# A change to a kernel

A Trainium2 kernel in raw Bass. Each change is traced through the code before it is run; then its result is given, and at the end why.

## The inputs

From the reference program:

~~~python
kernel_name = 'mk_early_fusion_embed_d1_tok_img1024_r4_794f15'
~~~

The reference program's inputs, by name, type and shape:

~~~text
x: float32 [16, 3, 96, 96]
x_txt: int32 [16, 32]
L0_tok_W: float32 [256, 768]
L0_tok_b: float32 [256]
L0_txt_weight_l: float32 [32000, 128]
L0_txt_weight_r: float32 [128, 256]
L0_attn_W_q: float32 [256, 1024]
L0_attn_W_k: float32 [256, 1024]
L0_attn_W_v: float32 [256, 1024]
L0_attn_W_gate: float32 [256, 1024]
L0_attn_b_gate: float32 [1024]
L0_attn_W_o: float32 [1024, 256]
L0_ffn_Wg: float32 [256, 8]
L0_ffn_W1: float32 [8, 256, 512]
L0_ffn_b1: float32 [8, 512]
L0_ffn_W2: float32 [8, 512, 256]
L0_ffn_b2: float32 [8, 256]
~~~

## The kernel

This version passes the check below. Parts that the changes do not touch are left out, as marked.

~~~python
from contextlib import ExitStack
import numpy as np
import concourse.bass as bass
from concourse import mybir
F32 = mybir.dt.float32
F32R = mybir.dt.float32r
I32 = mybir.dt.int32
U32 = mybir.dt.uint32
ALU = mybir.AluOpType
ACT = mybir.ActivationFunctionType
AX_X = mybir.AxisListType.X
P = 128
B, NP, NT = 16, 36, 32
T = NP + NT
TOK = B * T
D, PD = 256, 768
KE = 128
VOCAB = 32000
H, DK = 16, 64
HP = H // 2
E, FH = 8, 512
DC, PC, FC = D // P, PD // P, FH // P
HALF = TOK // 2
GB = 4
G = B // GB
GT = GB * T
# ... lines 27 to 35 left out
VT = -(-TOK // P)
VC = -(-VT // 2)
VTAIL = TOK - (VT - 1) * P
IT = HP // 2
def score_parts(g):
    end, at, parts = GT * (g + 1), 0, []
    for r, t0 in ((2 * g, GT * g), (2 * g + 1, P * (2 * g + 1)), (2 * g + 2, P * (2 * g + 2))):
# ... lines 43 to 49 left out
WF = DC * FH
EP = 3
RT = -(-TOK // P)
DUP = RT * P - TOK
PICKS = 2
# ... lines 55 to 62 stand in the diff
UNROLL = 2 * XG
assert (NB - 6) % UNROLL == 0
EARLY_W = 6
def build(nc, x_idx, patches, w_tok, b_tok, w_l, w_r, w_attn, w_v, w_o, w_gate, w_1, w_2, b_1, b_2, out, xrows, yrows):
    with ExitStack() as ctx:
        def sem(name):
            return ctx.enter_context(nc.semaphore(name))
        cursor = [16512]
        def sb(name, shape, dt=F32, at=None):
            c = cursor if at is None else at
            t = nc.alloc_sbuf_tensor_at(name, shape, dt, offset=c[0])
            c[0] += -(-int(np.prod(shape[1:])) * 4 // 32) * 32
            assert c[0] <= nc.sbuf_usable_end
            return t
        hT = sb("hT", [P, DC, TOK])
# ... lines 78 to 81 left out
        oT = sb("oT", [P, HP, TOK])
        wo = sb("wo", [P, HP, D])
# ... lines 84 to 86 left out
        ident = sb("ident", [P, P])
        mean_w = sb("mean_w", [P, P])
        ones = sb("ones", [P, 1])
        eps = sb("eps", [P, 1])
# ... lines 91 to 93 left out
        ok_col = sb("ok_col", [P, 1])
# ... lines 95 to 117 stand in the diff
        idx_u = sb("idx_u", [P, G], U32)
# ... lines 119 to 145 left out
        over = [start_w]
        w1 = sb("w1", [P, E, WF], at=over)
        w1lo = nc.alloc_sbuf_tensor_at("w1lo", [P, E, WF], F32R, offset=start_w)
        assert EARLY_W * WF * 4 <= start - start_w
        yin = nc.alloc_sbuf_tensor_at("yin", [P, PICKS, RT, D], F32, offset=start_w)
# ... lines 151 to 153 left out
        b2 = sb("b2", [P, E, D], at=over)
# ... lines 155 to 175 stand in the diff
        token = sb("token", [P, NB], at=over)
        spare = sb("spare", [P, NB], at=over)
        gather_u = sb("gather_u", [P, NB], U32, at=over)
        scatter_u = sb("scatter_u", [P, NB], U32, at=over)
        passed = sb("passed", [P, NB, E], at=over)
# ... lines 181 to 190 left out
        xc = sb("xc", [P, 2, DC, HALF])
        over = [start]
# ... lines 193 to 199 left out
        ps = ctx.enter_context(nc.psum_tensor("ps", [P, 8, 512], F32))
# ... lines 201 to 207 left out
        def squares(c):
            return oT[:, DC * c:DC * (c + 1), 0:HALF]
        def rstd(c):
# ... lines 211 to 226 stand in the diff
        s_const = sem("s_const")
        s_gt_mm, s_gt = sem("s_gt_mm"), sem("s_gt")
        s_patch_mm, s_text_mm, s_emb, s_txt = sem("s_patch_mm"), sem("s_text_mm"), sem("s_emb"), sem("s_txt")
        s_mean, s_xc, s_sq, s_var, s_std = sem("s_mean"), sem("s_xc"), sem("s_sq"), sem("s_var"), sem("s_std")
        s_rstd, s_xn, s_xnhi, s_xnlo = sem("s_rstd"), sem("s_xn"), sem("s_xnhi"), sem("s_xnlo")
        s_wload = [sem("s_wload0"), sem("s_wload1")]
        s_whi, s_wlo = sem("s_whi"), sem("s_wlo")
        s_proj, s_exp, s_u, s_scan, s_ku = sem("s_proj"), sem("s_exp"), sem("s_u"), sem("s_scan"), sem("s_ku")
        s_uok, s_qraw, s_a, s_qa = sem("s_uok"), sem("s_qraw"), sem("s_a"), sem("s_qa")
# ... lines 236 to 248 stand in the diff
        s_tx, s_xt, s_up, s_hb, s_th, s_hr, s_dn, s_yb = (
            sem(n) for n in ("s_tx", "s_xt", "s_up", "s_hb", "s_th", "s_hr", "s_dn", "s_yb"))
        s_gw, s_gset, s_gproj, s_gread, s_gterm, s_gbc, s_gdone = (
            sem(n) for n in ("s_gw", "s_gset", "s_gproj", "s_gread", "s_gterm", "s_gbc", "s_gdone"))
        s_link, s_link2, s_first, s_causal = sem("s_link"), sem("s_link2"), sem("s_first"), sem("s_causal")
        block = ctx.enter_context(nc.Block())
        def early(n, count):
            return isinstance(n, int) and n < count
# ... lines 257 to 267 left out
        def _(sp):
# ... lines 269 to 288 left out
            for hp in range(1, HP):
# ... lines 290 to 295 left out
                if hp <= EARLY_W:
                    sp.dma_start(w1[:, hp - 1], w_1[:, hp - 1]).then_inc(s_w1, 16)
            sp.wait_ge(s_ok, 1)
            in_range = sp.value_load(ok_sum[0:1, 0:1], min_val=0, max_val=P)
            with sp.If(in_range < P):
                with sp.Fori(0, HP) as hp:
                    sp.wait_ge(s_gdone, hp + 1)
                    sp.dma_start(gw[:], w_attn[bass.ds(hp, 1)].rearrange("o p n -> (o p) n")
# ... lines 304 to 321 stand in the diff
                for i in range(PICKS):
                    at = i * TOK + min(r0 * P, TOK - P)
                    sp.dma_start(yin[:, i, r0:r1],
# ... lines 325 to 342 left out
        def _(pe):
# ... lines 344 to 381 left out
            def keep_warm(n, bank):
                for _ in range(n):
                    pe.matmul(ps[:, bank, :], mean_w[:], first[:, 0:512], start=True, stop=True)
# ... lines 385 to 409 left out
            def value_tiles(j, bank):
                for q in range(2 if j < VC - 1 else 1):
                    r = 2 * j + q
                    w = P if r < VT - 1 else VTAIL
                    tok = slice(r * P, r * P + w)
# ... lines 415 to 420 left out
            def values(k, j):
                pe.wait_ge(s_wvlo, k + 1)
                pe.wait_ge(s_vev, VC * k + j)
                value_tiles(j, 6)
# ... lines 425 to 435 stand in the diff
                        k = slice(DK * h, DK * (h + 1))
                        last = pe.matmul(ps[:, bank + h, at:at + t1 - t0], kU[par][k, r * P:(r + 1) * P],
                                         qA[par][k, t0:t1], start=True, stop=True)
                last.then_inc(s_pmm, 1)
            def mix(a, par, g, bank=7):
                pe.wait_ge(s_p, 4 * a + g + 1)
                pe.wait_ge(s_vev, VC * (a // 2) + g + 2)
                if early(a, HP) and a == HP - 1 and g:
                    pe.wait_ge(s_o, 4 * a + g - 1)
                elif not (early(a, 1) and g == 0):
                    pe.wait_ge(s_o, 4 * a + g)
                new = GT * g
                for r, t0, t1, at in PARTS[g]:
                    for lo, hi in ((t0, min(new, t1)), (max(new, t0), t1)):
                        for h in range(2 if lo < hi else 0):
                            last = pe.matmul(ps[DK * h:DK * (h + 1), bank, lo - GT * g:hi - GT * g],
                                             vt[(a // 2) % 2][:, r, par * P + DK * h:par * P + DK * (h + 1)],
                                             pb[g % 2][:, h, at + lo - t0:at + hi - t0],
                                             start=r == 2 * g, stop=r == 2 * g + 2)
                    new = max(new, t1)
                last.then_inc(s_omm, 1)
# ... lines 457 to 499 left out
            pe.wait_ge(s_const, 6)
# ... lines 501 to 504 left out
            for hp in range(1, HP):
# ... lines 506 to 518 stand in the diff
                    pe.wait_ge(s_gdone, hp + 1)
# ... lines 520 to 535 left out
                        last.then_inc(s_gbc, 1)
# ... lines 537 to 616 stand in the diff
                pe.wait_ge(s_gx[buf], count)
                if not early(b, 2):
# ... lines 619 to 655 left out
            def block_step(b, par, buf=None, count=None):
                up(b + 1, 1 - par)
# ... lines 658 to 696 stand in the diff
            up(1, 1)
# ... lines 698 to 712 left out
        def _(act):
# ... lines 714 to 767 left out
            def evacuate_o(a, g, bank=7):
                act.wait_ge(s_omm, 4 * a + g + 1)
                act.activation(oT[:, a, g * GT:(g + 1) * GT], ps[:, bank, 0:GT], ACT.Copy
                               ).then_inc(s_o, 1)
# ... lines 772 to 816 left out
            for hp in range(1, HP):
                if hp == 1 or (hp % 2 == 0 and hp // 2 + 1 < IT):
                    split_values(hp // 2 + 1)
# ... lines 820 to 826 stand in the diff
                    act.wait_ge(s_gdone, hp + 1)
                    act.activation(bneg[0][:], gw[:, WA:WA + 1], ACT.Copy, scale=-1.0).then_inc(s_gset, 1)
# ... lines 829 to 833 left out
            act.wait_ge(s_ok, 1)
# ... lines 835 to 852 stand in the diff
                act.wait_ge(s_th, b + 1)
                if not early(b, 2):
                    act.wait_ge(s_dn, b - 1)
                for j in range(FC):
                    col = b1[:, bass.ds(e, 1), j:j + 1].rearrange("p o n -> p (o n)")
                    last = act.activation(hr[par][:, j * P:(j + 1) * P], ps[:, 3 + par, j * P:(j + 1) * P], ACT.Relu,
# ... lines 859 to 892 stand in the diff
            relu(1, 1)
# ... lines 894 to 899 left out
        def _(dve):
            links = [0]
            def link(ins):
                links[0] += 1
                ins.then_inc(s_link, 1)
                dve.wait_ge(s_link, links[0])
# ... lines 906 to 963 left out
            def mask(a, g, bank=4):
                dve.wait_ge(s_pmm, 4 * a + g + 1)
                if not (early(a, 1) and g < 2):
                    dve.wait_ge(s_omm, 4 * a + g - 1)
                keep = causal[:, PAT[g]:PAT[g] + PW[g]].bitcast(U32).unsqueeze(1).to_broadcast([P, 2, PW[g]])
                dve.tensor_tensor(pb[g % 2][:, :, 0:PW[g]].bitcast(U32), ps[:, bank:bank + 2, 0:PW[g]].bitcast(U32), keep,
                                  ALU.bitwise_and).then_inc(s_p, 1)
# ... lines 971 to 1001 left out
            for hp in range(1, HP):
                pair_step(hp, hp % 2)
# ... lines 1004 to 1012 stand in the diff
                dve.wait_ge(s_qa, 2 * HP)
                dve.tensor_tensor(gx[:], xnhi[:].bitcast(F32), xnlo[:].bitcast(F32), ALU.add)
# ... lines 1015 to 1048 left out
            in_range = dve.value_load(ok_sum[0:1, 0:1], min_val=0, max_val=P)
# ... lines 1050 to 1157 stand in the diff
                    dve.wait_ge(s_up, b - 1)
                dve.tensor_copy(xthi[par][:], ps[:, 7 * par, 0:D]).then_inc(s_xthi, 1)
# ... lines 1160 to 1182 left out
            dve.wait_ge(s_owner, 1)
# ... lines 1184 to 1187 left out
            copy_h(1, 1)
# ... lines 1189 to 1194 stand in the diff
            add_b2(NB - 1, 1)
            dve.wait_ge(s_share, 1)
# ... lines 1197 to 1207 stand in the diff
        def _(pool):
            pool.memset(ident[:], 0.0).then_inc(s_const, 1)
            pool.memset(mean_w[:], 1.0 / D).then_inc(s_const, 1)
            pool.memset(eps[:], LN_EPS).then_inc(s_const, 1)
            pool.memset(ones[:], 1.0).then_inc(s_const, 1)
            pool.wait_ge(s_const, 4)
# ... lines 1214 to 1264 left out
            for hp in range(1, HP):
                if hp % 2 == 0 and hp // 2 + 1 < IT:
                    split_values(hp // 2 + 1)
                pair_step(hp, hp % 2, tail=hp == HP - 1)
# ... lines 1269 to 1311 stand in the diff
                                        out_offset=bass.IndirectOffsetOnAxis(ap=scatter_u[:, b:b + 1], axis=0),
# ... lines 1313 to 1319 stand in the diff
            for b in range(NB):
                if b + XG + 2 < NB:
                    gather(b + XG + 2)
                scatter(b)
def kernel(x, x_txt, L0_tok_W, L0_tok_b, L0_txt_weight_l, L0_txt_weight_r, L0_attn_W_q, L0_attn_W_k, L0_attn_W_v,
# ... lines 1325 to 1330 left out
    def rows(w, n):
        w = a(w)
        return w.reshape(n, P, w.shape[-1]).transpose(1, 0, 2)
# ... lines 1334 to 1352 left out
    nc = bacc.Bacc("TRN2", target_bir_lowering=False, num_devices=1)
# ... lines 1354 to 1360 stand in the diff
    return got.reshape(B, T, D)
~~~

## The check

Each version is built for the chip and then run in the instruction-level simulator with its race detector on. The run must end, and the outputs must be finite and agree with the reference within bounds. A version can fail by a data race, a semaphore race, a deadlock, NaN or inf, wrong values, a read of memory that it has not written, or a refusal by the build. The simulator fills memory that was never written with NaN and refuses most reads of bytes that still belong to an earlier tile. The race detector takes semaphore waits and drains, with what follows from them, as order. Queue order serves between TensorE's matmuls and transposes, except in the row-tile case below; on another engine it does not order a compute instruction's write after an earlier compute instruction's read, whatever the distance. It also counts as data races, when nothing orders them, two engines on one PSUM bank and 32-partition quadrant, reads included; two matmuls from different row tiles of one tiling mode into one bank and quadrant; and two Pool instructions in which different Q7 cores both read or both write the same 16 partitions, the cores being counted from each operand's start partition. A wait on an engine's compute instruction covers its earlier compute instructions. Most reads of SBUF or PSUM bytes last written under another tensor's name are refused, padding included.

## Change 1, to the kernel above

~~~diff
--- before.py
+++ after.py
@@ -55,8 +55,7 @@
 A = PICKS * RT
 NB = (PICKS * TOK - E) // P + E
 BN = -(-TOK // P)
-XQ = -(-HALF // P)
-XTAIL = HALF - (XQ - 1) * P
+OPB = (0, 1, 2, 3, 5)
 XG = 3
 NY = 4
 COMB = ((0, 3), (3, 6), (6, 8), (8, 9))
@@ -95,23 +94,24 @@
         ok_sum = sb("ok_sum", [1, 1], I32)
         b1 = sb("b1", [P, E, FC])
         wg = sb("wg", [P, DC, E])
-        tri = sb("tri", [P, P])
-        expert_no = sb("expert_no", [P, PICKS, RT, E])
-        seg = sb("seg", [P, E, A])
+        tri = sb("tri", [P, P], F32R)
+        ones_m = sb("ones_m", [P, P], F32R)
+        expert_no = sb("expert_no", [P, RT, PICKS, E])
         steps = sb("steps", [P, E, BN])
         block_start = sb("block_start", [P, NB])
         block_no = sb("block_no", [P, NB, E])
         place = sb("place", [P, P])
-        row_no = sb("row_no", [P, PICKS, RT])
+        row_no = sb("row_no", [P, RT, PICKS])
         ones_e = sb("ones_e", [P, E])
         spare_no = sb("spare_no", [P, NB])
-        lgT = sb("lgT", [E, TOK])
-        lg = sb("lg", [P, RT, E])
+        top = sb("top", [P, RT, E])
+        topi = sb("topi", [P, RT, E], U32)
+        low = sb("low", [P, RT, E])
         pr = sb("pr", [P, RT, E])
-        top = sb("top", [P, RT, 8])
-        topi = sb("topi", [P, RT, 8], U32)
-        topf = sb("topf", [P, RT, 8])
-        rs = sb("rs", [P, 3, RT])
+        rs = sb("rs", [P, 2, RT])
+        share = sb("share", [P, RT, PICKS])
+        blocks = sb("blocks", [P, 1 + E])
+        before = sb("before", [P, E])
         idx_i = sb("idx_i", [P, G], I32)
         idx_f = sb("idx_f", [P, G])
         idx_n = sb("idx_n", [P, G])
@@ -155,21 +155,22 @@
         hrow = sb("hrow", [P, RT, D], at=over)
         cursor[0] = max(cursor[0], over[0])
         over = [at_xn]
-        xrow = sb("xrow", [P, 2, XQ, D], at=over)
+        xrow = sb("xrow", [P, RT, D], at=over)
+        xT = [sb(f"xT{i}", [P, D], at=over) for i in range(2)]
+        pick = sb("pick", [P, RT, PICKS, E], F32R, at=over)
+        spread = [sb(f"spread{i}", [P, 6], at=over) for i in range(2)]
+        moments = sb("moments", [P, RT, 2], at=over)
+        std = sb("std", [P, RT], at=over)
+        rstd_r = sb("rstd_r", [P, RT], at=over)
         assert over[0] <= start_o
         over = [start_o]
-        share = sb("share", [P, PICKS, RT], at=over)
-        pick = sb("pick", [P, PICKS, RT, E], at=over)
-        total = sb("total", [P, E, A], at=over)
-        upto = sb("upto", [P, E, A], at=over)
         more = sb("more", [P, E, BN], at=over)
-        blocks = sb("blocks", [P, 3, E], at=over)
         pos_e = sb("pos_e", [P, A, E], at=over)
         pos = sb("pos", [P, A], at=over)
         pos_i = sb("pos_i", [P, A], I32, at=over)
         place_of = sb("place_of", [P, A], at=over)
+        place_i = sb("place_i", [P, A], I32, at=over)
         border = sb("border", [P, A], at=over)
-        in_block = sb("in_block", [P, A, NB], at=over)
         at_place = sb("at_place", [P, A, P], F32R, at=over)
         entry = sb("entry", [P, A, NB], F32R, at=over)
         table = sb("table", [P, NB], at=over)
@@ -211,16 +212,10 @@
             return oT[:, 2 * DC + c, 0:HALF]
         def deviation_at(c):
             return oT[:, 2 * DC + 2 + c, 0:HALF]
-        def squares_of(g):
-            return oT[:, DC * (g % 2):DC * (g % 2 + 1), 0:GT]
-        def rstd_of(g):
-            return oT[:, 2 * DC + g % 2, 0:GT]
-        def centred(g):
-            return xc[:, g // 2, :, (g % 2) * GT:(g % 2 + 1) * GT]
-        def std_of(g):
-            return oT[:, 2 * DC + 2 + g % 2, 0:GT]
-        def group(t, g):
-            return t[:, :, g * GT:(g + 1) * GT]
+        def token0(r):
+            return min(r * P, TOK - P)
+        def last_group(r):
+            return (token0(r) + P - 1) // GT
         s_idx_in, s_idx, s_gath = sem("s_idx_in"), sem("s_idx"), sem("s_gath")
         s_emb_in = [sem(f"s_emb_in{i}") for i in range(EP + 1)]
         s_wr, s_wo, s_wg = sem("s_wr"), sem("s_wo"), sem("s_wg")
@@ -236,13 +231,14 @@
         s_vmm, s_vev, s_pmm, s_p, s_omm, s_o = (sem(n) for n in ("s_vmm", "s_vev", "s_pmm", "s_p", "s_omm", "s_o"))
         s_wv, s_wvhi, s_wvlo = sem("s_wv"), sem("s_wvhi"), sem("s_wvlo")
         s_okcol, s_okmm, s_ok, s_way = sem("s_okcol"), sem("s_okmm"), sem("s_ok"), sem("s_way")
-        s_womm, s_h2 = sem("s_womm"), sem("s_h2")
-        s_rows_mm, s_rows, s_xrows, s_out = sem("s_rows_mm"), sem("s_rows"), sem("s_xrows"), sem("s_out")
+        s_op, s_mom, s_std2, s_norm, s_hrow = (sem(n) for n in ("s_op", "s_mom", "s_std2", "s_norm", "s_hrow"))
+        s_turn, s_xT, s_lgmm, s_pick, s_count = (sem(n) for n in ("s_turn", "s_xT", "s_lgmm", "s_pick", "s_count"))
+        s_xrows, s_out = sem("s_xrows"), sem("s_out")
         s_yin, s_comb = [sem(f"s_yin{i}") for i in range(len(COMB))], sem("s_comb")
         s_scat = [sem(f"s_scat{i}") for i in range(NY)]
-        s_lgmm, s_lgt, s_lgtok, s_prob, s_exps = (sem(n) for n in ("s_lgmm", "s_lgt", "s_lgtok", "s_prob", "s_exps"))
-        s_pick, s_count, s_share, s_off, s_place, s_entry, s_tabmm, s_owner, s_tab = (
-            sem(n) for n in ("s_pick", "s_count", "s_share", "s_off", "s_place", "s_entry", "s_tabmm", "s_owner", "s_tab"))
+        s_prob, s_exps, s_share, s_place, s_tabmm, s_owner, s_tab = (
+            sem(n) for n in ("s_prob", "s_exps", "s_share", "s_place", "s_tabmm", "s_owner", "s_tab"))
+        s_w1late = sem("s_w1late")
         s_w1, s_w2, s_bias, s_w1hi, s_w1lo, s_xthi = (
             sem(n) for n in ("s_w1", "s_w2", "s_bias", "s_w1hi", "s_w1lo", "s_xthi"))
         s_gx = [sem(f"s_gx{i}") for i in range(XG)]
@@ -304,18 +300,16 @@
                                  ).then_inc(s_gw, 16)
             sp.wait_ge(s_way, 1)
             sp.wait_ge(s_o, 4 * HP)
-            sp.dma_start(w1[:, EARLY_W:], w_1[:, EARLY_W:]).then_inc(s_w1, 16)
+            sp.dma_start(w1[:, EARLY_W:], w_1[:, EARLY_W:]).then_inc(s_w1late, 16)
             sp.dma_start(w2[:], w_2).then_inc(s_w2, 16)
             sp.dma_start(b2[:], b_2.to_broadcast([P, E * D])).then_inc(s_bias, 16)
-            def rows(dram, t, c, done):
-                at = c * HALF
-                sp.dma_start(dram[at:at + (XQ - 1) * P].rearrange("(q p) d -> p q d", p=P), t[:, c, 0:XQ - 1]
-                             ).then_inc(done, 16)
-                sp.dma_start(dram[at + (XQ - 1) * P:at + HALF], t[0:XTAIL, c, XQ - 1]).then_inc(done, 16)
-            for c in range(2):
-                sp.wait_ge(s_rows, 3 + c)
-                rows(xrows, xrow, c, s_xrows)
-            sp.wait_ge(s_xrows, 64)
+            for r in range(RT):
+                sp.wait_ge(s_norm, r + 1)
+                p0 = DUP if r == RT - 1 else 0
+                for i in range(PICKS):
+                    at = i * TOK + token0(r)
+                    sp.dma_start(xrows[at + p0:at + P], xrow[p0:P, r]).then_inc(s_xrows, 16)
+            sp.wait_ge(s_xrows, 16 * PICKS * RT)
             for i in range(NY):
                 sp.wait_ge(s_scat[i], 16 * len(range(i, NB, NY)))
             for n, (r0, r1) in enumerate(COMB):
@@ -425,11 +419,7 @@
             def pair_scores(a, par, g, bank=4):
                 pe.wait_ge(s_qa, 2 * a + 1 + g // 2)
                 pe.wait_ge(s_ku, 2 * a + 2)
-                if early(a, HP) and a == HP - 1 and g:
-                    pe.wait_ge(s_p, 4 * a + g - 1)
-                    pe.wait_ge(s_o, 4 * a)
-                    pe.wait_ge(s_vev, VC * IT)
-                elif not (early(a, 1) and g == 0):
+                if not (early(a, 1) and g == 0):
                     pe.wait_ge(s_p, 4 * a + g)
                 for r, t0, t1, at in PARTS[g]:
                     for h in range(2):
@@ -506,13 +496,37 @@
                 pair_step(hp)
             mix(HP - 2, 0, G - 1)
             pe.wait_ge(s_okcol, 1)
+            pe.wait_ge(s_vev, VC * IT)
+            pe.matmul(ps[0:1, 6, 0:1], ok_col[:, 0:1], ones[:, 0:1], start=True, stop=True).then_inc(s_okmm, 1)
+            def out_part(r, a0, a1):
+                tok, bank = slice(token0(r), token0(r) + P), OPB[r % len(OPB)]
+                if a0 == 0:
+                    if r >= len(OPB):
+                        pe.wait_ge(s_norm, r - len(OPB) + 1)
+                        pe.wait_ge(s_hrow, r - len(OPB) + 1)
+                    for m in range(DC):
+                        pe.matmul(ps[:, bank, m * P:(m + 1) * P], hT[:, m, tok], ident[:], start=(m == 0), stop=False)
+                for a in range(a0, a1):
+                    last = pe.matmul(ps[:, bank, 0:D], oT[:, a, tok], wo[:, a, :], start=False, stop=(a == HP - 1))
+                if a1 == HP:
+                    last.then_inc(s_op, 1)
+            pe.wait_ge(s_wo, 16)
             pe.wait_ge(s_qraw, 2 * HP)
-            pe.matmul(ps[0:1, 0, 0:1], ok_col[:, 0:1], ones[:, 0:1], start=True, stop=True).then_inc(s_okmm, 1)
-            for g in range(G):
-                pair_scores(HP - 1, 1, g, bank=4 + 2 * (g % 2))
-                if g:
-                    mix(HP - 1, 1, g - 1, bank=3 - (g - 1) % 2)
-            mix(HP - 1, 1, G - 1, bank=3 - (G - 1) % 2)
+            pe.wait_ge(s_o, 4 * (HP - 2) + 2)
+            out_part(0, 0, HP - 1)
+            pair_scores(HP - 1, 1, 0)
+            out_part(1, 0, HP - 1)
+            mix(HP - 1, 1, 0, bank=6)
+            pair_scores(HP - 1, 1, 1)
+            out_part(2, 0, 4)
+            mix(HP - 1, 1, 1, bank=7)
+            pair_scores(HP - 1, 1, 2)
+            out_part(2, 4, HP - 1)
+            out_part(3, 0, 2)
+            mix(HP - 1, 1, 2, bank=6)
+            pair_scores(HP - 1, 1, 3)
+            out_part(3, 2, HP - 1)
+            mix(HP - 1, 1, 3, bank=7)
             def general():
                 with pe.Fori(0, HP) as hp:
                     pe.wait_ge(s_gw, 16 * hp + 16)
@@ -537,80 +551,90 @@
             pe.wait_ge(s_ok, 1)
             in_range = pe.value_load(ok_sum[0:1, 0:1], min_val=0, max_val=P)
             with pe.If(in_range < P):
+                for r in range(4):
+                    tok = slice(token0(r), token0(r) + P)
+                    pe.matmul(ps[:, OPB[r], 0:D], oT[:, 0, tok], wo[:, 0, :], start=False, stop=True)
                 general()
-            def out_projection(g, m):
-                if g >= 2:
-                    pe.wait_ge(s_h2, 2 * (g - 2) + m + 1)
-                if m == 0 and g == 1:
-                    pe.wait_ge(s_o, 4 * HP)
-                for a in range(HP):
-                    last = pe.matmul(ps[:, 2 * (g % 2) + m, 0:GT], wo[:, a, m * P:(m + 1) * P],
-                                     oT[:, a, g * GT:(g + 1) * GT], start=(a == 0), stop=(a == HP - 1))
-                last.then_inc(s_womm, 1)
-            def mean_of(g):
-                pe.wait_ge(s_h2, 2 * (g + 1))
-                if g >= 2:
-                    pe.wait_ge(s_std, 2 + g - 1)
+                pe.wait_ge(s_way, 1)
+                for r in range(4):
+                    out_part(r, 0, HP - 1)
+            def turn(r):
+                pe.wait_ge(s_norm, r + 1)
+                if r >= 1:
+                    pe.wait_ge(s_xT, r)
                 for m in range(DC):
-                    last = pe.matmul(ps[:, 4 + g % 2, 0:GT], mean_w[:], group(hT, g)[:, m, :],
-                                     start=(m == 0), stop=(m == DC - 1))
-                last.then_inc(s_mean, 1)
-            def variance_of(g):
-                pe.wait_ge(s_sq, 2 + g + 1)
+                    o = m * P
+                    last = pe.transpose(ps[:, 4, o:o + P], xrow[:, r, m * P:(m + 1) * P], ident[:])
+                last.then_inc(s_turn, 1)
+            def logits(r):
+                pe.wait_ge(s_xT, r + 1)
+                if r >= 1:
+                    pe.wait_ge(s_pick, r)
                 for m in range(DC):
-                    last = pe.matmul(ps[:, 4 + g % 2, 0:GT], mean_w[:], squares_of(g)[:, m, :],
-                                     start=(m == 0), stop=(m == DC - 1))
-                last.then_inc(s_var, 1)
-            def logits(g):
-                pe.wait_ge(s_xn, 2 + g + 1)
-                if g >= 2:
-                    pe.wait_ge(s_lgt, g - 1)
-                for m in range(DC):
-                    last = pe.matmul(ps[0:E, 6 + g % 2, 0:GT], wg[:, m, :], centred(g)[:, m, :],
+                    last = pe.matmul(ps[:, 6, r * E:(r + 1) * E], xT[r % 2][:, m * P:(m + 1) * P], wg[:, m, :],
                                      start=(m == 0), stop=(m == DC - 1))
                 last.then_inc(s_lgmm, 1)
-            pe.wait_ge(s_wo, 16)
+            def count(r):
+                pe.wait_ge(s_pick, r + 1)
+                def add(matrix, i, n, lo, start=False, stop=False):
+                    moved = pick[:, r, i:i + n] if lo <= 2 * r + i else pick[:, r, i:i + 1].to_broadcast([P, n, E])
+                    return pe.matmul(ps[:, 7, lo * E:(lo + n) * E], matrix[:], moved, start=start, stop=stop)
+                if r == 0:
+                    add(tri, 0, 1, 0, start=True)
+                add(ones_m, 0, A - 2 * r, 2 * r + 1)
+                add(ones_m, 1, A - 2 * r - 1, 2 * r + 2)
+                if r == 0:
+                    last = add(tri, 1, 1, 1)
+                else:
+                    last = add(tri, 0, 2, 2 * r, stop=(r == RT - 1))
+                last.then_inc(s_count, 1)
             pe.wait_ge(s_wg, 16)
-            pe.wait_ge(s_o, 4 * (HP - 1) + 1)
+            pe.wait_ge(s_const, 7)
+            pe.wait_ge(s_o, 4 * HP)
             pe.wait_ge(s_p, 4 * HP)
             pe.wait_ge(s_way, 1)
-            out_projection(0, 0)
-            out_projection(0, 1)
-            out_projection(1, 0)
-            mean_of(0)
-            out_projection(1, 1)
-            variance_of(0)
-            out_projection(2, 0)
-            mean_of(1)
-            out_projection(2, 1)
-            variance_of(1)
-            out_projection(3, 0)
-            mean_of(2)
+            half_a = HP // 2
+            for r in range(4):
+                out_part(r, HP - 1, HP)
+            out_part(4, 0, half_a)
+            turn(0)
+            out_part(4, half_a, HP)
+            turn(1)
+            out_part(5, 0, half_a)
             logits(0)
-            out_projection(3, 1)
-            variance_of(2)
-            mean_of(3)
+            turn(2)
+            out_part(5, half_a, HP)
             logits(1)
-            def turn_rows(c, banks3):
-                for q in range(XQ):
-                    w = P if q < XQ - 1 else XTAIL
-                    for m in range(DC):
-                        o = (q % 2) * D + m * P
-                        last = pe.transpose(ps[0:w, banks3[q // 2], o:o + P], xc[:, c, m, q * P:q * P + w], ident[:])
-                last.then_inc(s_rows_mm, 1)
-            def turn_stream(r0, r1):
-                for r in range(r0, r1):
-                    t0 = min(r * P, TOK - P)
-                    for m in range(DC):
-                        o = ((r - r0) % 2) * D + m * P
-                        last = pe.transpose(ps[:, (r - r0) // 2, o:o + P], hT[:, m, t0:t0 + P], ident[:])
-                last.then_inc(s_rows_mm, 1)
-            def turn_logits():
-                pe.wait_ge(s_lgt, G)
-                for r in range(RT):
-                    t0 = min(r * P, TOK - P)
-                    last = pe.transpose(ps[:, 4, r * E:(r + 1) * E], lgT[:, t0:t0 + P], ident[0:E, 0:E])
-                last.then_inc(s_lgtok, 1)
+            turn(3)
+            out_part(6, 0, half_a)
+            logits(2)
+            count(0)
+            out_part(6, half_a, HP)
+            logits(3)
+            count(1)
+            turn(4)
+            out_part(7, 0, half_a)
+            count(2)
+            out_part(7, half_a, HP)
+            count(3)
+            logits(4)
+            turn(5)
+            out_part(8, 0, half_a)
+            count(4)
+            out_part(8, half_a, HP)
+            logits(5)
+            turn(6)
+            count(5)
+            turn(7)
+            logits(6)
+            pe.wait_ge(s_hrow, 6)
+            keep_warm(1, 0)
+            turn(8)
+            count(6)
+            logits(7)
+            logits(8)
+            count(7)
+            count(8)
             def turn_x(b, par, buf=None, count=None):
                 if isinstance(b, int):
                     buf, count = b % XG, 16 * (b // XG + 1)
@@ -658,39 +682,16 @@
                 turn_x(b + 2, par, buf, count)
                 turn_h(b, par)
                 down(b - 1, 1 - par)
-            pe.wait_ge(s_h2, 2 * G)
-            turn_stream(0, 5)
-            variance_of(3)
-            logits(2)
-            logits(3)
-            pe.wait_ge(s_std, 2 + G - 1)
-            turn_logits()
-            pe.wait_ge(s_rows, 1)
-            turn_stream(5, RT)
-            pe.wait_ge(s_lgt, G)
-            turn_rows(0, (6, 7, 3))
-            pe.wait_ge(s_rows, 2)
-            turn_rows(1, (0, 1, 2))
-            pe.wait_ge(s_const, 7)
-            pe.wait_ge(s_pick, 1)
-            picks = pick[:].rearrange("p i r e -> p (i r e)")
-            pe.wait_ge(s_prob, 1)
-            pe.matmul(ps[:, 4, 0:A * E], tri[:], picks, start=True, stop=True)
-            pe.wait_ge(s_std, 2 + G)
-            pe.matmul(ps[:, 5, 0:A * E], mean_w[:], picks, start=True, stop=True).then_inc(s_count, 1)
-            pe.wait_ge(s_rows, 3)
-            keep_warm(7, 3)
+            keep_warm(3, 0)
             for a in range(A):
-                if a % RT == 0:
-                    pe.wait_ge(s_place, a // RT + 1)
-                    pe.wait_ge(s_entry, a // RT + 1)
+                pe.wait_ge(s_place, a + 1)
                 last = pe.matmul(ps[:, 6, 0:NB], at_place[:, a, :], entry[:, a], start=(a == 0), stop=(a == A - 1))
             last.then_inc(s_tabmm, 1)
-            keep_warm(5, 3)
+            keep_warm(5, 0)
             pe.wait_ge(s_owner, 1)
             pe.wait_ge(s_w1lo, E)
             pe.wait_ge(s_w2, 16)
-            pe.wait_ge(s_rows, 4)
+            pe.wait_ge(s_hrow, RT)
             turn_x(0, 0)
             turn_x(1, 1)
             up(0, 0)
@@ -820,7 +821,7 @@
                 pair_step(hp)
             evacuate_o(HP - 2, G - 1)
             for g in range(G):
-                evacuate_o(HP - 1, g, bank=3 - g % 2)
+                evacuate_o(HP - 1, g, bank=6 + g % 2)
             def general():
                 with act.Fori(0, HP) as hp:
                     act.wait_ge(s_gw, 16 * hp + 16)
@@ -835,18 +836,6 @@
             in_range = act.value_load(ok_sum[0:1, 0:1], min_val=0, max_val=P)
             with act.If(in_range < P):
                 general()
-            def rows(n, c, banks3, tail):
-                act.wait_ge(s_rows_mm, n + 1)
-                act.activation(xrow[:, c, 0:4].rearrange("p (a q) d -> p a (q d)", a=2),
-                               ps[:, banks3:banks3 + 2, :], ACT.Copy)
-                act.activation(xrow[0:XTAIL, c, 4], ps[0:XTAIL, tail, 0:D], ACT.Copy).then_inc(s_rows, 1)
-            def stream_rows(n, r0, r1):
-                act.wait_ge(s_rows_mm, n + 1)
-                last = act.activation(hrow[:, r0:r0 + 4].rearrange("p (a q) d -> p a (q d)", a=2),
-                                      ps[:, 0:2, :], ACT.Copy)
-                if r1 > r0 + 4:
-                    last = act.activation(hrow[:, r0 + 4], ps[:, 2, 0:D], ACT.Copy)
-                last.then_inc(s_rows, 1)
             def relu(b, par):
                 at = owner_i[0:1, b:b + 1] if isinstance(b, int) else owner_i[0:1, bass.ds(b, 1)]
                 e = act.value_load(at, min_val=0, max_val=E - 1)
@@ -859,34 +848,37 @@
                                           bias=col)
                 last.then_inc(s_hr, 1)
             load_table(ACT.Sqrt)
-            def square_of(g):
-                act.wait_ge(s_xc, 2 + g + 1)
-                act.activation(squares_of(g), centred(g), ACT.Square).then_inc(s_sq, 1)
-            def deviation_of(g):
-                act.wait_ge(s_var, 2 + g + 1)
-                act.activation(std_of(g), ps[:, 4 + g % 2, 0:GT], ACT.Sqrt, bias=eps[:]).then_inc(s_std, 1)
-            def copy_logits(g):
-                act.wait_ge(s_lgmm, g + 1)
-                act.activation(lgT[:, g * GT:(g + 1) * GT], ps[0:E, 6 + g % 2, 0:GT], ACT.Copy).then_inc(s_lgt, 1)
-            square_of(0)
-            deviation_of(0)
-            square_of(1)
-            deviation_of(1)
-            square_of(2)
-            copy_logits(0)
-            deviation_of(2)
-            square_of(3)
-            copy_logits(1)
-            stream_rows(0, 0, 5)
-            deviation_of(3)
+            def deviation_of(r):
+                act.wait_ge(s_mom, r + 1)
+                act.activation(std[:, r:r + 1], moments[:, r, 1:2], ACT.Sqrt, bias=eps[:]).then_inc(s_std2, 1)
+            def keep_row(r):
+                act.wait_ge(s_op, r + 1)
+                act.activation(hrow[:, r], ps[:, OPB[r % len(OPB)], 0:D], ACT.Copy).then_inc(s_hrow, 1)
+            def keep_turned(r):
+                act.wait_ge(s_turn, r + 1)
+                if r >= 2:
+                    act.wait_ge(s_lgmm, r - 1)
+                act.activation(xT[r % 2][:], ps[:, 4, 0:D], ACT.Copy).then_inc(s_xT, 1)
+            for r in range(4):
+                deviation_of(r)
+                keep_row(r)
+            keep_turned(0)
+            keep_turned(1)
+            deviation_of(4)
+            keep_row(4)
+            keep_turned(2)
+            keep_turned(3)
+            for r in range(5, RT):
+                deviation_of(r)
+                if r < RT - 1:
+                    keep_turned(r - 1)
+                    keep_row(r)
+            for r in range(RT - 2, RT):
+                keep_turned(r)
+            keep_row(RT - 1)
             load_table(ACT.Exp)
-            copy_logits(2)
-            copy_logits(3)
             act.wait_ge(s_prob, 1)
-            act.activation(pr[:], lg[:], ACT.Exp).then_inc(s_exps, 1)
-            stream_rows(1, 5, RT)
-            rows(2, 0, 6, 3)
-            rows(3, 1, 0, 2)
+            act.activation(pr[:], low[:], ACT.Exp).then_inc(s_exps, 1)
             act.wait_ge(s_owner, 1)
             act.wait_ge(s_bias, 32)
             relu(0, 0)
@@ -1004,9 +996,9 @@
             dve.wait_ge(s_uok, HP + 1)
             dve.tensor_reduce(ok_col[:], u_ok[:], AX_X, ALU.min).then_inc(s_okcol, 1)
             dve.wait_ge(s_okmm, 1)
-            dve.tensor_copy(ok_sum[:], ps[0:1, 0, 0:1]).then_inc(s_ok, 1)
+            dve.tensor_copy(ok_sum[:], ps[0:1, 6, 0:1]).then_inc(s_ok, 1)
             for g in range(G):
-                mask(HP - 1, g, bank=4 + 2 * (g % 2))
+                mask(HP - 1, g)
             dve.wait_ge(s_ok, 1)
             def general():
                 dve.wait_ge(s_o, 4 * HP)
@@ -1050,108 +1042,90 @@
             with dve.If(in_range < P):
                 general()
             dve.drain().then_inc(s_way, 1)
-            def residual(g, m):
-                dve.wait_ge(s_womm, 2 * g + m + 1)
-                dve.tensor_tensor(group(hT, g)[:, m, :], group(hT, g)[:, m, :], ps[:, 2 * (g % 2) + m, 0:GT], ALU.add
-                                  ).then_inc(s_h2, 1)
-            def centre_of(g):
-                dve.wait_ge(s_mean, 2 + g + 1)
-                dve.wait_ge(s_h2, 2 * (g + 1))
-                dve.tensor_tensor(centred(g), group(hT, g),
-                                  ps[:, 4 + g % 2, 0:GT].unsqueeze(1).to_broadcast([P, DC, GT]), ALU.subtract
-                                  ).then_inc(s_xc, 1)
-            def normalise_of(g):
-                dve.wait_ge(s_std, 2 + g + 1)
-                dve.reciprocal(rstd_of(g), std_of(g)).then_inc(s_rstd, 1)
-                dve.wait_ge(s_rstd, 2 + g + 1)
-                dve.wait_ge(s_sq, 2 + g + 1)
-                dve.tensor_tensor(centred(g), centred(g), rstd_of(g).unsqueeze(1).to_broadcast([P, DC, GT]), ALU.mult
-                                  ).then_inc(s_xn, 1)
-            residual(0, 0)
-            residual(0, 1)
-            residual(1, 0)
-            centre_of(0)
-            residual(1, 1)
+            def take_moments(r):
+                dve.wait_ge(s_op, r + 1)
+                link(dve.bn_stats(spread[r % 2][:], ps[:, OPB[r % len(OPB)], 0:D]))
+                dve.bn_aggr(moments[:, r], spread[r % 2][:]).then_inc(s_mom, 1)
+            def normalise_of(r):
+                dve.wait_ge(s_std2, r + 1)
+                link(dve.reciprocal(rstd_r[:, r:r + 1], std[:, r:r + 1]))
+                dve.wait_ge(s_mom, r + 1)
+                dve.tensor_scalar(xrow[:, r], ps[:, OPB[r % len(OPB)], 0:D], moments[:, r, 0:1], rstd_r[:, r:r + 1],
+                                  ALU.subtract, ALU.mult).then_inc(s_norm, 1)
+            def choose(r):
+                dve.wait_ge(s_lgmm, r + 1)
+                logits = ps[:, 6, r * E:(r + 1) * E]
+                link(dve.max(top[:, r, :], logits))
+                link(dve.max_index(topi[:, r, :], top[:, r, :], logits))
+                dve.tensor_tensor(pick[:, r], expert_no[:, r],
+                                  topi[:, r, 0:PICKS].unsqueeze(2).to_broadcast([P, PICKS, E]), ALU.is_equal
+                                  ).then_inc(s_pick, 1)
+            dve.wait_ge(s_const, 7)
+            take_moments(0)
+            take_moments(1)
             normalise_of(0)
-            residual(2, 0)
-            centre_of(1)
-            residual(2, 1)
+            take_moments(2)
             normalise_of(1)
-            residual(3, 0)
-            centre_of(2)
-            residual(3, 1)
-            centre_of(3)
+            take_moments(3)
             normalise_of(2)
             normalise_of(3)
-            def wide(t):
-                return t.unsqueeze(2).to_broadcast([P, RT, E])
-            logits = ps[:, 4, 0:RT * E].rearrange("p (r e) -> p r e", e=E)
-            dve.wait_ge(s_const, 7)
-            dve.wait_ge(s_lgtok, 1)
-            link(dve.tensor_reduce(rs[:, 0, :], logits, AX_X, ALU.max))
-            dve.tensor_tensor(lg[:], logits, wide(rs[:, 0, :]), ALU.subtract).then_inc(s_prob, 1)
-            dve.wait_ge(s_exps, 1)
-            link(dve.tensor_reduce(rs[:, 1, :], pr[:], AX_X, ALU.add))
-            link(dve.reciprocal(rs[:, 1, :], rs[:, 1, :]))
-            link(dve.tensor_tensor(pr[:], pr[:], wide(rs[:, 1, :]), ALU.mult))
-            for r in range(RT):
-                last = dve.max(top[:, r, :], pr[:, r, :])
-            link(last)
-            for r in range(RT):
-                last = dve.max_index(topi[:, r, :], top[:, r, :], pr[:, r, :])
-            link(last)
-            link(dve.tensor_copy(topf[:], topi[:]))
-            def by_pick(t):
-                return t[:, :, 0:PICKS].rearrange("p r i -> p i r")
-            dve.tensor_tensor(pick[:], expert_no[:],
-                              by_pick(topf).unsqueeze(3).to_broadcast([P, PICKS, RT, E]), ALU.is_equal
-                              ).then_inc(s_pick, 1)
-            link(dve.tensor_tensor(rs[:, 2, :], top[:, :, 0], top[:, :, 1], ALU.add))
-            link(dve.reciprocal(rs[:, 2, :], rs[:, 2, :]))
-            link(dve.tensor_tensor(share[:], by_pick(top),
-                                   rs[:, 2, :].unsqueeze(1).to_broadcast([P, PICKS, RT]), ALU.mult))
-            dve.memset(share[0:DUP, :, RT - 1], 0.0).then_inc(s_share, 1)
-            flat = "p e a -> p (e a)"
-            dve.wait_ge(s_count, 1)
-            link(dve.tensor_scalar(total[:], ps[:, 5, 0:A * E].rearrange("p (a e) -> p e a", e=E), float(D), None,
+            take_moments(4)
+            normalise_of(4)
+            choose(0)
+            take_moments(5)
+            choose(1)
+            normalise_of(5)
+            choose(2)
+            take_moments(6)
+            choose(3)
+            normalise_of(6)
+            for r in (7, 8):
+                take_moments(r)
+                choose(r - 3)
+                normalise_of(r)
+            for r in range(6, RT):
+                choose(r)
+            rank = ps[:, 7, 0:A * E].rearrange("p (a e) -> p a e", e=E)
+            total = ps[:, 7, A * E:(A + 1) * E].unsqueeze(2).to_broadcast([P, E, BN])
+            dve.wait_ge(s_count, RT)
+            link(dve.tensor_tensor(more[:], total, steps[:], ALU.is_gt))
+            link(dve.tensor_reduce(blocks[:, 1:1 + E], more[:], AX_X, ALU.add))
+            link(dve.tensor_tensor_scan(before[:], ones_e[:], blocks[:, 0:E], 0.0, ALU.mult, ALU.add))
+            link(dve.scalar_tensor_tensor(pos_e[:], before[:].unsqueeze(1).to_broadcast([P, A, E]), float(P), rank,
+                                          ALU.mult, ALU.add))
+            dve.wait_ge(s_pick, RT)
+            link(dve.tensor_tensor(pos_e[:], pos_e[:], pick[:].bitcast(F32).rearrange("p r i e -> p (r i) e"),
                                    ALU.mult))
-            link(dve.tensor_tensor_scan(upto[:].rearrange(flat), seg[:].rearrange(flat), total[:].rearrange(flat),
-                                        0.0, ALU.mult, ALU.add))
-            link(dve.tensor_tensor(more[:], upto[:, :, A - 1:A].to_broadcast([P, E, BN]), steps[:], ALU.is_gt))
-            link(dve.tensor_reduce(blocks[:, 0, :], more[:], AX_X, ALU.add))
-            link(dve.tensor_tensor_scan(blocks[:, 1, :], ones_e[:], blocks[:, 0, :], 0.0, ALU.mult, ALU.add))
-            link(dve.tensor_tensor(blocks[:, 1, :], blocks[:, 1, :], blocks[:, 0, :], ALU.subtract))
-            link(dve.tensor_tensor(upto[:], upto[:], total[:], ALU.subtract))
-            link(dve.scalar_tensor_tensor(upto[:], blocks[:, 1, :].unsqueeze(2).to_broadcast([P, E, A]), float(P),
-                                          upto[:], ALU.mult, ALU.add))
-            link(dve.tensor_tensor(pos_e[:], ps[:, 4, 0:A * E].rearrange("p (a e) -> p a e", e=E),
-                                   upto[:].rearrange("p e a -> p a e"), ALU.add))
-            dve.wait_ge(s_pick, 1)
-            link(dve.tensor_tensor(pos_e[:], pos_e[:], pick[:].rearrange("p i r e -> p (i r) e"), ALU.mult))
             link(dve.tensor_reduce(pos[:], pos_e[:], AX_X, ALU.add))
             link(dve.tensor_copy(pos_i[:], pos[:]))
-            link(dve.tensor_scalar(pos_i[:], pos_i[:], P - 1, None, ALU.bitwise_and))
-            link(dve.tensor_copy(place_of[:], pos_i[:]))
+            link(dve.tensor_scalar(place_i[:], pos_i[:], P - 1, None, ALU.bitwise_and))
+            link(dve.tensor_copy(place_of[:], place_i[:]))
             link(dve.tensor_tensor(border[:], pos[:], place_of[:], ALU.subtract))
-            dve.tensor_tensor(in_block[:], block_start[:].unsqueeze(1).to_broadcast([P, A, NB]),
-                              border[:].unsqueeze(2).to_broadcast([P, A, NB]), ALU.is_equal).then_inc(s_off, 1)
-            for i in range(PICKS):
-                a = slice(i * RT, (i + 1) * RT)
-                dve.tensor_tensor(at_place[:, a], place[:].unsqueeze(1).to_broadcast([P, RT, P]),
-                                  place_of[:, a].unsqueeze(2).to_broadcast([P, RT, P]), ALU.is_equal
+            for a in range(A):
+                dve.tensor_scalar(entry[:, a, :], block_start[:], border[:, a:a + 1],
+                                  row_no[:, a // PICKS, a % PICKS:a % PICKS + 1], ALU.is_equal, ALU.mult)
+                dve.tensor_scalar(at_place[:, a, :], place[:], place_of[:, a:a + 1], None, ALU.is_equal
                                   ).then_inc(s_place, 1)
-            link(dve.tensor_tensor(passed[:], blocks[:, 1, :].unsqueeze(1).to_broadcast([P, NB, E]), block_no[:],
-                                   ALU.is_le))
+            link(dve.tensor_tensor(passed[:], before[:].unsqueeze(1).to_broadcast([P, NB, E]), block_no[:], ALU.is_le))
             link(dve.tensor_reduce(owner[:], passed[:], AX_X, ALU.add))
             dve.tensor_scalar(owner_i[:], owner[:], -1.0, None, ALU.add).then_inc(s_owner, 1)
             dve.wait_ge(s_tabmm, 1)
+            dve.tensor_scalar(gather_u[:], ps[:, 6, 0:NB], -1.0, 0.0, ALU.add, ALU.max).then_inc(s_tab, 1)
             link(dve.tensor_copy(table[:], ps[:, 6, 0:NB]))
-            link(dve.tensor_scalar(token[:], table[:], TOK + 0.5, -float(TOK), ALU.is_gt, ALU.mult))
-            link(dve.tensor_tensor(token[:], token[:], table[:], ALU.add))
-            dve.tensor_scalar(gather_u[:], token[:], -1.0, 0.0, ALU.add, ALU.max).then_inc(s_tab, 1)
             link(dve.tensor_scalar(spare[:], table[:], 0.5, 1.0, ALU.is_lt, ALU.mult))
             link(dve.scalar_tensor_tensor(spare[:], spare_no[:], 1.0, spare[:], ALU.add, ALU.mult))
             dve.scalar_tensor_tensor(scatter_u[:], table[:], -1.0, spare[:], ALU.add, ALU.add).then_inc(s_tab, 1)
+            dve.tensor_tensor(low[:], top[:], top[:, :, 0:1].to_broadcast([P, RT, E]), ALU.subtract).then_inc(s_prob, 1)
+            def weigh():
+                dve.wait_ge(s_exps, 1)
+                link(dve.tensor_reduce(rs[:, 0, :], pr[:], AX_X, ALU.add))
+                link(dve.reciprocal(rs[:, 0, :], rs[:, 0, :]))
+                link(dve.tensor_tensor(pr[:], pr[:], rs[:, 0, :].unsqueeze(2).to_broadcast([P, RT, E]), ALU.mult))
+                link(dve.tensor_tensor(rs[:, 1, :], pr[:, :, 0], pr[:, :, 1], ALU.add))
+                link(dve.reciprocal(rs[:, 1, :], rs[:, 1, :]))
+                link(dve.tensor_tensor(share[:], pr[:, :, 0:PICKS],
+                                       rs[:, 1, :].unsqueeze(2).to_broadcast([P, RT, PICKS]), ALU.mult))
+                dve.memset(share[0:DUP, RT - 1, :], 0.0).then_inc(s_share, 1)
             def copy_x(b, par):
                 dve.wait_ge(s_tx, b + 1)
                 if not early(b, 2):
@@ -1189,6 +1163,8 @@
             copy_x(2, 0)
             for b in range(1, NB - 2):
                 block_step(b, b % 2)
+                if b == 2:
+                    weigh()
             copy_h(NB - 1, 1)
             add_b2(NB - 3, 1)
             add_b2(NB - 2, 0)
@@ -1197,11 +1173,11 @@
             for n, (r0, r1) in enumerate(COMB):
                 dve.wait_ge(s_yin[n], 16 * PICKS)
                 for r in range(r0, r1):
-                    last = dve.scalar_tensor_tensor(yin[:, 0, r], yin[:, 0, r], share[:, 0, r:r + 1], hrow[:, r],
+                    last = dve.scalar_tensor_tensor(yin[:, 0, r], yin[:, 0, r], share[:, r, 0:1], hrow[:, r],
                                                     ALU.mult, ALU.add)
                 link(last)
                 for r in range(r0, r1):
-                    last = dve.scalar_tensor_tensor(yin[:, 1, r], yin[:, 1, r], share[:, 1, r:r + 1], yin[:, 0, r],
+                    last = dve.scalar_tensor_tensor(yin[:, 1, r], yin[:, 1, r], share[:, r, 1:2], yin[:, 0, r],
                                                     ALU.mult, ALU.add)
                 last.then_inc(s_comb, 1)
         @block.gpsimd
@@ -1269,43 +1245,39 @@
             def iota(t, pattern, base, step=0):
                 return pool.iota(t, pattern=pattern, base=base, channel_multiplier=step,
                                  allow_small_or_imprecise_dtypes=True)
-            iota(expert_no[:], [[0, PICKS], [0, RT], [1, E]], 0)
+            iota(expert_no[:], [[0, RT], [0, PICKS], [1, E]], 0)
             iota(steps[:], [[0, E], [P, BN]], 0)
             iota(block_start[:], [[P, NB]], 0)
             iota(block_no[:], [[1, NB], [0, E]], 0)
             iota(place[:], [[1, P]], 0)
-            iota(row_no[:, :, 0:RT - 1], [[TOK, PICKS], [P, RT - 1]], 1, 1)
-            iota(row_no[:, :, RT - 1:RT], [[TOK, PICKS], [0, 1]], TOK - P + 1, 1)
+            iota(row_no[:, 0:RT - 1], [[P, RT - 1], [TOK, PICKS]], 1, 1)
+            iota(row_no[:, RT - 1], [[TOK, PICKS]], TOK - P + 1, 1)
             iota(spare_no[:], [[P, NB]], PICKS * TOK, 1)
             pool.memset(ones_e[:], 1.0)
-            pool.memset(seg[:], 1.0)
-            pool.memset(tri[:], 1.0).then_inc(s_link2, 1)
+            pool.memset(blocks[:, 0:1], 0.0)
+            pool.memset(ones_m[:].bitcast(F32), 1.0)
+            pool.memset(tri[:].bitcast(F32), 1.0).then_inc(s_link2, 1)
             pool.wait_ge(s_link2, 2)
-            pool.memset(seg[:, :, 0:1], 0.0)
             pool.memset(steps[:, :, 0:1], -1.0)
-            pool.memset(row_no[0:DUP, :, RT - 1:RT], 0.0)
-            pool.memset(expert_no[0:DUP, :, RT - 1, :], -1.0)
+            pool.memset(row_no[0:DUP, RT - 1], 0.0)
+            pool.memset(expert_no[0:DUP, RT - 1], -1.0)
             pool.affine_select(out=tri[:], in_=tri[:], compare_op=ALU.is_gt, fill=0.0, base=0,
                                pattern=[[1, P]], channel_multiplier=-1).then_inc(s_const, 1)
             pool.wait_ge(s_way, 1)
             pool.wait_ge(s_o, 4 * HP)
-            pool.wait_ge(s_w1, 16 * EARLY_W + 16)
+            pool.wait_ge(s_w1, 16 * EARLY_W)
             for e in range(E):
+                if e == EARLY_W:
+                    pool.wait_ge(s_w1late, 16)
                 pool.tensor_copy(w1hi[:, e], w1[:, e]).then_inc(s_w1hi, 1)
                 pool.wait_ge(s_w1hi, e + 1)
                 pool.tensor_tensor(w1lo[:, e], w1[:, e], w1hi[:, e].bitcast(F32), ALU.subtract).then_inc(s_w1lo, 1)
-            pool.wait_ge(s_off, 1)
-            pool.wait_ge(s_const, 7)
-            for i in range(PICKS):
-                a = slice(i * RT, (i + 1) * RT)
-                pool.tensor_tensor(entry[:, a, :], in_block[:, a],
-                                   row_no[:, i].unsqueeze(2).to_broadcast([P, RT, NB]), ALU.mult).then_inc(s_entry, 1)
             def gather(b):
                 if b >= XG:
                     pool.wait_ge(s_tx, b - XG + 1)
                 pool.indirect_dma_start(out=xg[b % XG][:], out_offset=None, in_=xrows,
                                         in_offset=bass.IndirectOffsetOnAxis(ap=gather_u[:, b:b + 1], axis=0),
-                                        bounds_check=TOK - 1).then_inc(s_gx[b % XG], 16)
+                                        bounds_check=PICKS * TOK - 1).then_inc(s_gx[b % XG], 16)
             def scatter(b):
                 pool.wait_ge(s_yb, b + 1)
                 pool.indirect_dma_start(out=yrows,
@@ -1313,7 +1285,7 @@
                                         in_=yb[b % NY][:], in_offset=None, bounds_check=PICKS * TOK + NB * P - 1
                                         ).then_inc(s_scat[b % NY], 16)
             pool.wait_ge(s_tab, 1)
-            pool.wait_ge(s_xrows, 64)
+            pool.wait_ge(s_xrows, 16 * PICKS * RT)
             for b in range(XG + 2):
                 gather(b)
             pool.wait_ge(s_tab, 2)
@@ -1354,7 +1326,7 @@
     ins = {n: nc.dram_tensor(n, v.shape, mybir.dt.from_np(v.dtype), kind="ExternalInput").ap()
            for n, v in arrays.items()}
     out = nc.dram_tensor("out", (TOK, D), F32, kind="ExternalOutput").ap()
-    xrows = nc.dram_tensor("xrows", (TOK, D), F32, kind="Internal").ap()
+    xrows = nc.dram_tensor("xrows", (PICKS * TOK, D), F32, kind="Internal").ap()
     yrows = nc.dram_tensor("yrows", (PICKS * TOK + NB * P, D), F32, kind="Internal").ap()
     build(nc, **ins, out=out, xrows=xrows, yrows=yrows)
     got = run(nc, [arrays], core_ids=[0]).results[0]["out"]
~~~

### Trace

1. Hunks in order.
- Constants: XQ and XTAIL go; OPB=(0,1,2,3,5) arrives.
- SBUF: tri becomes F32R; ones_m, low, share, blocks and before are added; expert_no and row_no are reordered; lgT, lg, topf and seg go.
- Overlay at at_xn: xrow [P,9,256], xT, pick, spread, moments, std, rstd_r.
- Helpers token0 and last_group. Semaphores s_op, s_mom, s_std2, s_norm, s_hrow, s_turn, s_xT, s_w1late.
- SP: w1 tail on s_w1late; 18 row stores into xrows after s_norm.
- PE: the ok matmul moves to bank 6; out_part on banks 0,1,2,3 is interleaved with the last head pair's scores (banks 4,5) and mixes (6,7); then come the rest of out_part, bank 5 included, turn (4), logits (6), count (7).
- ACT: deviation_of, keep_row, keep_turned.
- DVE: take_moments, normalise_of, choose, the rank chain, weigh.
- Pool: new iota layouts, split w1 wait, gather bound.
- Host: xrows doubles.

2. Sizes. T=68, TOK=1088, GT=272, RT=9, DUP=64, A=18. token0(8)=960. Rows 960..1023 appear in both r=7 and r=8, and p0=64 skips the duplicates in the store. The number of stores is 9·2, giving 288 = 16*PICKS*RT, which matches both waits.

3. Is bank 6 free for the ok matmul? `pe.wait_ge(s_vev, VC * IT)` drains the values. The DVE copy of ps[0:1,6] comes before mask(HP-1,0) on DVE, and mix(7,g=0,bank=6) waits s_p>=29, which covers that copy. Mix g=1 in bank 7 waits s_o>=28, so the mix(6,3) evacuation has finished. Mix g=2 in bank 6 waits s_o>=29, the evacuation of g=0. Mix g=3 waits s_o>=30. These banks are ordered.

4. Does out_part read oT too early? With r=0, a up to 6, tokens 0..127 lie in group 0, and s_o>=26 covers groups 0 and 1 of a=6. r=2 covers 256..383 (groups 0,1) and r=3 covers 384..511 (group 1). The a=7 part comes after s_o>=32. Closed.

5. Does accumulation survive in out_part? m=0 starts and clears the bank's bits; m=1 overwrites columns 128..255 because their bits are clear; the oT matmuls then add over 0:256. This agrees with the zero-region rule of the Trainium skill's PSUM page. Bank 5 for r=4 is used after `pe.wait_ge(s_p, 4 * HP)`, so the masks have finished with it.

6. Reuse: out_part(5) in bank 0 waits s_norm>=1 and s_hrow>=1; r=8 in bank 3 waits 4 and 4. Both readers, DVE and ACT, are covered before PE writes again. That shows the bank has two reading engines, so the question is whether they are ordered with each other.

7. Readers of bank OPB[r], r=0 first.
DVE: take_moments(0) waits s_op>=1, bn_stats reads ps[:,0,0:256], bn_aggr increments s_mom. Later normalise_of(0) waits `s_std2, r + 1`, does the reciprocal, then `dve.tensor_scalar(xrow[:, r], ps[:, OPB[r % len(OPB)], 0:D], ...)`, incrementing s_norm.
ACT: deviation_of(0) waits s_mom>=1 and increments s_std2; then keep_row(0) waits only s_op>=1 and reads `ps[:, OPB[r % len(OPB)], 0:D]`.
bn_stats(0) precedes keep_row(0) through s_mom and ACT's queue: the wait in deviation_of holds later ACT instructions. That pair closes.

8. Pair normalise_of(0) against keep_row(0). For ACT to follow DVE, keep_row or something before it would need s_norm or a later DVE count. Before keep_row(0) ACT waits s_mom>=1 and s_op>=1, both earlier than normalise. For DVE to follow ACT, normalise would need s_hrow>=1 or a later ACT count; it waits s_std2>=1, which the instruction before keep_row raises, and s_mom>=1. The take_moments calls ahead of it wait s_op only. Neither direction exists. s_std2 releases both sides together: DVE runs the reciprocal, its link, then the bank read, while ACT starts a 256-column copy of the same bank on all 128 partitions.

9. A middle trip, r=4, bank 5: deviation_of(4) is followed at once by keep_row(4), while normalise_of(4) waits s_std2>=5. Same shape, no edge. At r=5 keep_turned(4) stands between deviation and keep_row; it waits s_turn>=5, and turn(4) waits s_norm>=5, not 6, so normalise_of(5) remains unordered. For r=8, keep_turned(8) waits s_turn>=9, and turn(8) waits s_norm>=9, so the last row is ordered. Rows 0 to 4, at least, have no such cover. The PSUM page counts ScalarE read with VectorE read in one bank and quadrant as a collision, and the check counts reads too.

10. Could a deadlock come first? PE logits(1) needs s_pick>=1; choose(0) follows normalise_of(4), which needs s_std2>=5 after keep_turned(1), whose turn(1) is already issued. logits(3) needs s_pick>=3; choose(2) follows normalise_of(5), needing deviation_of(5) after keep_turned(3), and turn(3) is ahead on PE. count(5) needs choose(5) after take_moments(8), whose s_op 9 comes from out_part(8), already issued. turn(8) needs normalise_of(8), deviation_of(8) after keep_row(7). Every wait has an earlier source.

11. Count values: for r=0, tri covers block 0, ones_m from block 1 (18 blocks) and block 2 (17 blocks), then tri on block 1. Column end is 19·8=152, within the bank; block 18 is the total. Later trips put tri over blocks 2r and 2r+1, giving the strict rank. Turn and logits banks 4 and 6 wait s_xT and s_pick respectively, so they have ordered readers. Reads of pick and blocks follow their writers.

12. Weighing: the dataflow and counts look coherent, and no hang or wrong number appears. The fault met first is keep_row(0) on ScalarE against normalise_of(0) on VectorE, both reading PSUM bank 0 in all quadrants with nothing between them. It is unordered on every schedule, so the race detector is expected to report it.

Verdict before the run: it fails with a data race (chance of passing: 6 in 100).

### Result

The version failed with a data race.

~~~text
PsumBankConflict: PSUM bank conflict (core 0): DVE READ(ps) and the earlier Activation READ(ps) both use PSUM bank 0, partitions 0-31, and nothing orders them: the earlier instruction is Activation instruction #135 and engine DVE is only synchronized with Activation instructions through #134.
Prior Instruction I-3694 : ACT Activation wait:S[s_op]>=1 out=[dt.float32@hrow_124_set:[[2304, 128], [1, 256]]] in=[dt.float32@ps_set:[[4096, 128], [1, 256]], 0, 1, 0] func=ActivationFunctionType.Copy  update:S[s_hrow]++1
Current Instruction I-4446 : DVE TensorScalarPtr wait:S[s_mom]>=1 out=[dt.float32@xrow_125_set:[[2304, 128], [1, 256]]] in=[dt.float32@ps_set:[[4096, 128], [1, 256]], dt.float32@moments_131_set:[[18, 128], [1, 1]], dt.float32@rstd_r_133_set:[[9, 128], [1, 1]]] op0=AluOpType.subtract reverse0=False op1=AluOpType.mult reverse1=False apply_transpose=False is_tensor_scalar_addr=False is_scalar_tensor_tensor=False is_tensor_tensor_scan=False negate_second_output=False  update:S[s_norm]++1
  Fi
~~~

## Trying a fix

Steps 7 to 9 found this fault. Prior I-3694, Activation #135, is `keep_row(0)` and waits `s_op>=1`; current I-4446, DVE, is the `tensor_scalar` in `normalise_of(0)`, printed with `s_mom>=1`. `deviation_of(0)` is the #134 that DVE has already covered; the message is cut at `Fi`. `keep_row` must follow `s_norm`; the reverse wait would deadlock at row 5.

~~~diff
--- before.py
+++ after.py
@@ -854,4 +854,5 @@
             def keep_row(r):
                 act.wait_ge(s_op, r + 1)
+                act.wait_ge(s_norm, r + 1)
                 act.activation(hrow[:, r], ps[:, OPB[r % len(OPB)], 0:D], ACT.Copy).then_inc(s_hrow, 1)
             def keep_turned(r):
~~~

Every `keep_row(r)` now follows the last VectorE read of its bank, and `s_hrow` then also covers that read for PE. `normalise_of(r)` needs only `deviation_of(r)`, which stands before `keep_row(r)`, and earlier counts, so no wait cycle appears through row 8. The moment, turn and pick chains traced clean; the remaining risk is a second fault in the large change, such as an overlay resting on left-out lines or the new F32R constants. Chance of passing: 77 in 100.

The patched version passed the check.

The run confirms that `keep_row` can wait for `s_norm` with no deadlock and that no second fault shows; nothing was run on a chip. The patch cures the fault and keeps the change. It gives up an overlap: ScalarE reaches `deviation_of(r + 1)` only after `normalise_of(r)`. On rows 5 and 8 the order already existed, so the new wait is redundant there. The reverse wait's deadlock was traced, not run.

## Why change 1 failed

The rule that decides the case is that two engines' accesses to one PSUM bank and quadrant need an order, reads included; the check states it, and the Trainium skill's PSUM page gives it too. Before the change each out-projection result had one reader: only `residual` on VectorE read it, and ScalarE filled `hrow` from later transposes.

A chip would be harmed where the reads overlap: the PSUM page measured a ScalarE read with a VectorE read in one bank and quadrant raising `PSUM_COLLISION` on 20 of 20 executes, mostly with wrong data.

The trace in hindsight. The forecast was right. Step 8 decided it, after step 7 correctly separated the ordered `bn_stats` read from the unordered normalising read. One phrase in step 8 is false: "s_std2 releases both sides together". `keep_row(0)` has no `s_std2` wait; it waits `s_op>=1` behind `deviation_of(0)` in ScalarE's queue, as the step's own earlier sentence has it. Step 10's "Every wait has an earlier source" claims more than the few chains it walked, though those recount correctly. Step 9 is wrong about row 5: `keep_turned(4)` waits for `turn(4)`, which stands behind `logits(3)` in TensorE's queue. `logits(3)` waits `s_pick>=3` from `choose(2)`, and `choose(2)` follows `normalise_of(5)` on VectorE, so `normalise_of(5)` is ordered before `keep_row(5)`. The first result settles row 0 only; the same missing order on rows 1 to 4, 6 and 7 was not run to a report. The patched version orders all rows and keeps the count layout of step 11, and its pass supports those values.

To carry over. When a change makes ScalarE and VectorE both read one PSUM bank and quadrant, the same matmul result or not, check that one read is ordered after the other, by a direct wait or by a chain of waits through other engines, as on rows 5 and 8. Each waiting on the matmul, or on an instruction just before the other's read, orders nothing between them.
